# Expert pass and output stage: ring slots released by the result semaphore instead of the scatter semaphores, scatter indices copied to a buffer of their own, and the load and add schedule shifted

A Trainium2 kernel in raw Bass, reviewed for correctness before it was run.

## The reference

~~~python
import numpy as np
import jax
import jax.numpy as jnp
def _softmax(x, axis=-1):
    return jax.nn.softmax(x, axis=axis)
def _gelu(x):
    return jax.nn.gelu(x, approximate=True)
def _silu(x):
    return jax.nn.silu(x)
def _sigmoid(x):
    return jax.nn.sigmoid(x)
def _layernorm(x, axis=-1, eps=1e-05):
    m = jnp.mean(x, axis=axis, keepdims=True)
    v = jnp.var(x, axis=axis, keepdims=True)
    return (x - m) / jnp.sqrt(v + eps)
def _scatter_add(tgt, idx, src, axis=0):
    return tgt.at[idx].add(src)
def _segment_sum(src, seg, n):
    return jax.ops.segment_sum(src, seg, n)
kernel_name = 'mk_metaformer_d1_conv_nchw256_r4_6d8907'
def setup_inputs(seed: int=0):
    np.random.seed(seed)
    _w = jnp.asarray
    def _rec_inputs():
        import jax
        import jax.numpy as jnp
        _gk = jax.random.key(seed)
        x = -0.0002091 + 1 * jax.random.normal(jax.random.fold_in(_gk, 1), (32, 64, 56, 56), jnp.float32)
        return x
    x = _rec_inputs()
    def _L0_conv_setup():
        import jax, jax.numpy as jnp
        import numpy as np
        N, C, H, W = (32, 64, 56, 56)
        EPS = 1e-05
        def bin_act(x):
            return jnp.sign(x)
        def bin_weight(w):
            scale = jnp.mean(jnp.abs(w), axis=(1, 2, 3), keepdims=True)
            return jnp.sign(w) * scale
        def conv(x, w, stride, pad):
            return jax.lax.conv_general_dilated(x, w, (stride, stride), [(pad, pad), (pad, pad)], dimension_numbers=('NCHW', 'OIHW', 'NCHW'))
        def bn(x, gamma, beta, mean, var):
            c = lambda v: v[None, :, None, None]
            inv = gamma * jax.lax.rsqrt(var + EPS)
            return x * c(inv) + c(beta - mean * inv)
        def rprelu(x, move, slope, bias):
            c = lambda v: v[None, :, None, None]
            y = x + c(move)
            y = jnp.where(y > 0, y, c(slope) * y)
            return y + c(bias)
        key = jax.random.key(seed)
        ks = jax.random.split(key, 20)
        f = jnp.float32
        d = {}
        d['x'] = jax.random.normal(ks[0], (N, C, H, W), f)
        d['move1_bias'] = 0.01 * jax.random.normal(ks[1], (C,), f)
        d['w3'] = 0.1 * jax.random.normal(ks[2], (C, C, 3, 3), f)
        d['bn1_gamma'] = 1.0 + 0.1 * jax.random.normal(ks[3], (C,), f)
        d['bn1_beta'] = 0.1 * jax.random.normal(ks[4], (C,), f)
        d['bn1_mean'] = 0.1 * jax.random.normal(ks[5], (C,), f)
        d['bn1_var'] = jax.random.uniform(ks[6], (C,), f, 0.5, 1.5)
        d['prelu1_move'] = 0.01 * jax.random.normal(ks[7], (C,), f)
        d['prelu1_slope'] = 0.25 + 0.01 * jax.random.normal(ks[8], (C,), f)
        d['prelu1_bias'] = 0.01 * jax.random.normal(ks[9], (C,), f)
        d['move2_bias'] = 0.01 * jax.random.normal(ks[10], (C,), f)
        d['w_pw'] = 0.1 * jax.random.normal(ks[11], (C, C, 1, 1), f)
        d['bn2_gamma'] = 1.0 + 0.1 * jax.random.normal(ks[12], (C,), f)
        d['bn2_beta'] = 0.1 * jax.random.normal(ks[13], (C,), f)
        d['bn2_mean'] = 0.1 * jax.random.normal(ks[14], (C,), f)
        d['bn2_var'] = jax.random.uniform(ks[15], (C,), f, 0.5, 1.5)
        d['prelu2_move'] = 0.01 * jax.random.normal(ks[16], (C,), f)
        d['prelu2_slope'] = 0.25 + 0.01 * jax.random.normal(ks[17], (C,), f)
        d['prelu2_bias'] = 0.01 * jax.random.normal(ks[18], (C,), f)
        return d
    _L0_conv_all = _L0_conv_setup()
    _L0_conv_in = {k: v for k, v in _L0_conv_all.items() if k in ('move1_bias', 'w3', 'bn1_gamma', 'bn1_beta', 'bn1_mean', 'bn1_var', 'prelu1_move', 'prelu1_slope', 'prelu1_bias', 'move2_bias', 'w_pw', 'bn2_gamma', 'bn2_beta', 'bn2_mean', 'bn2_var', 'prelu2_move', 'prelu2_slope', 'prelu2_bias')}
    del _L0_conv_all
    def _L0_ffn_setup():
        import math
        import jax, jax.numpy as jnp
        import numpy as np
        CAPACITY_FACTOR = 1.25
        key = jax.random.key(seed)
        ks = jax.random.split(key, 5)
        B, L, D, F, E = (8, 2048, 64, 256, 8)
        h = jax.random.normal(ks[0], (B, L, D), dtype=jnp.float32)
        gate_w = jax.random.normal(ks[1], (D, E), dtype=jnp.float32) * 0.02
        gate_b = jnp.zeros((E,), dtype=jnp.float32)
        w1 = jax.random.normal(ks[2], (E, D, F), dtype=jnp.float32) * (1.0 / math.sqrt(D))
        b1 = jnp.zeros((E, F), dtype=jnp.float32)
        w2 = jax.random.normal(ks[3], (E, F, D), dtype=jnp.float32) * (1.0 / math.sqrt(F))
        b2 = jnp.zeros((E, D), dtype=jnp.float32)
        return {'h': h, 'gate_w': gate_w, 'gate_b': gate_b, 'w1': w1, 'b1': b1, 'w2': w2, 'b2': b2}
    _L0_ffn_all = _L0_ffn_setup()
    _L0_ffn_in = {k: v for k, v in _L0_ffn_all.items() if k in ('gate_w', 'gate_b', 'w1', 'b1', 'w2', 'b2')}
    del _L0_ffn_all
    return {'x': x, 'L0_conv_move1_bias': _L0_conv_in['move1_bias'], 'L0_conv_w3': _L0_conv_in['w3'], 'L0_conv_bn1_gamma': _L0_conv_in['bn1_gamma'], 'L0_conv_bn1_beta': _L0_conv_in['bn1_beta'], 'L0_conv_bn1_mean': _L0_conv_in['bn1_mean'], 'L0_conv_bn1_var': _L0_conv_in['bn1_var'], 'L0_conv_prelu1_move': _L0_conv_in['prelu1_move'], 'L0_conv_prelu1_slope': _L0_conv_in['prelu1_slope'], 'L0_conv_prelu1_bias': _L0_conv_in['prelu1_bias'], 'L0_conv_move2_bias': _L0_conv_in['move2_bias'], 'L0_conv_w_pw': _L0_conv_in['w_pw'], 'L0_conv_bn2_gamma': _L0_conv_in['bn2_gamma'], 'L0_conv_bn2_beta': _L0_conv_in['bn2_beta'], 'L0_conv_bn2_mean': _L0_conv_in['bn2_mean'], 'L0_conv_bn2_var': _L0_conv_in['bn2_var'], 'L0_conv_prelu2_move': _L0_conv_in['prelu2_move'], 'L0_conv_prelu2_slope': _L0_conv_in['prelu2_slope'], 'L0_conv_prelu2_bias': _L0_conv_in['prelu2_bias'], 'L0_ffn_gate_w': _L0_ffn_in['gate_w'], 'L0_ffn_gate_b': _L0_ffn_in['gate_b'], 'L0_ffn_w1': _L0_ffn_in['w1'], 'L0_ffn_b1': _L0_ffn_in['b1'], 'L0_ffn_w2': _L0_ffn_in['w2'], 'L0_ffn_b2': _L0_ffn_in['b2']}
def reference(x, L0_conv_move1_bias, L0_conv_w3, L0_conv_bn1_gamma, L0_conv_bn1_beta, L0_conv_bn1_mean, L0_conv_bn1_var, L0_conv_prelu1_move, L0_conv_prelu1_slope, L0_conv_prelu1_bias, L0_conv_move2_bias, L0_conv_w_pw, L0_conv_bn2_gamma, L0_conv_bn2_beta, L0_conv_bn2_mean, L0_conv_bn2_var, L0_conv_prelu2_move, L0_conv_prelu2_slope, L0_conv_prelu2_bias, L0_ffn_gate_w, L0_ffn_gate_b, L0_ffn_w1, L0_ffn_b1, L0_ffn_w2, L0_ffn_b2):
    import jax
    import jax.numpy as jnp
    def _L0_conv_ref(x, move1_bias, w3, bn1_gamma, bn1_beta, bn1_mean, bn1_var, prelu1_move, prelu1_slope, prelu1_bias, move2_bias, w_pw, bn2_gamma, bn2_beta, bn2_mean, bn2_var, prelu2_move, prelu2_slope, prelu2_bias):
        import jax, jax.numpy as jnp
        import numpy as np
        N, C, H, W = (32, 64, 56, 56)
        EPS = 1e-05
        def bin_act(x):
            return jnp.sign(x)
        def bin_weight(w):
            scale = jnp.mean(jnp.abs(w), axis=(1, 2, 3), keepdims=True)
            return jnp.sign(w) * scale
        def conv(x, w, stride, pad):
            return jax.lax.conv_general_dilated(x, w, (stride, stride), [(pad, pad), (pad, pad)], dimension_numbers=('NCHW', 'OIHW', 'NCHW'))
        def bn(x, gamma, beta, mean, var):
            c = lambda v: v[None, :, None, None]
            inv = gamma * jax.lax.rsqrt(var + EPS)
            return x * c(inv) + c(beta - mean * inv)
        def rprelu(x, move, slope, bias):
            c = lambda v: v[None, :, None, None]
            y = x + c(move)
            y = jnp.where(y > 0, y, c(slope) * y)
            return y + c(bias)
        out1 = x + move1_bias[None, :, None, None]
        out1 = conv(bin_act(out1), bin_weight(w3), 1, 1)
        out1 = bn(out1, bn1_gamma, bn1_beta, bn1_mean, bn1_var)
        out1 = x + out1
        out1 = rprelu(out1, prelu1_move, prelu1_slope, prelu1_bias)
        out2 = out1 + move2_bias[None, :, None, None]
        out2 = conv(bin_act(out2), bin_weight(w_pw), 1, 0)
        out2 = bn(out2, bn2_gamma, bn2_beta, bn2_mean, bn2_var)
        out2 = out2 + out1
        out2 = rprelu(out2, prelu2_move, prelu2_slope, prelu2_bias)
        return out2
    def _L0_ffn_ref(h, gate_w, gate_b, w1, b1, w2, b2):
        import math
        import jax, jax.numpy as jnp
        import numpy as np
        CAPACITY_FACTOR = 1.25
        B, L, D = h.shape
        E = gate_w.shape[1]
        T = B * L
        C = max(1, math.ceil(CAPACITY_FACTOR * T / E))
        x = h.reshape(T, D)
        logits = x @ gate_w + gate_b
        probs = jax.nn.softmax(logits, axis=-1)
        idx = jnp.argmax(probs, axis=-1)
        prb = jnp.take_along_axis(probs, idx[:, None], axis=1)[:, 0]
        one_hot = jax.nn.one_hot(idx, E, dtype=jnp.float32)
        pos = (jnp.cumsum(one_hot, axis=0) * one_hot).sum(-1).astype(jnp.int32) - 1
        kept = pos < C
        pos_safe = jnp.where(kept, pos, C)
        buf = jnp.zeros((E, C, D), dtype=h.dtype).at[idx, pos_safe].set(x, mode='drop')
        hmid = jax.nn.relu(jnp.einsum('ecd,edf->ecf', buf, w1) + b1[:, None, :])
        ybuf = jnp.einsum('ecf,efd->ecd', hmid, w2) + b2[:, None, :]
        pos_g = jnp.minimum(pos, C - 1)
        y_tok = ybuf[idx, pos_g] * (prb * kept)[:, None]
        y = y_tok.reshape(B, L, D)
        y = jnp.nan_to_num(y, nan=0.0, posinf=10000.0, neginf=-10000.0)
        return y
    def _gn(v, G=32, eps=1e-05):
        B_, C_, H_, W_ = v.shape
        g = v.reshape(B_, G, C_ // G, H_, W_)
        m = jnp.mean(g, axis=(2, 3, 4), keepdims=True)
        s = jnp.var(g, axis=(2, 3, 4), keepdims=True)
        return ((g - m) / jnp.sqrt(s + eps)).reshape(v.shape)
    def _ln_c(v, eps=1e-06):
        m = jnp.mean(v, axis=1, keepdims=True)
        s = jnp.var(v, axis=1, keepdims=True)
        return (v - m) / jnp.sqrt(s + eps)
    def _ln_t(v, eps=1e-05):
        m = jnp.mean(v, axis=-1, keepdims=True)
        s = jnp.var(v, axis=-1, keepdims=True)
        return (v - m) / jnp.sqrt(s + eps)
    def _to_tokens(v):
        B_, C_, H_, W_ = v.shape
        return v.reshape(B_, C_, H_ * W_).transpose(0, 2, 1)
    def _from_tokens(t, like):
        B_, C_, H_, W_ = like.shape
        return t.transpose(0, 2, 1).reshape(B_, C_, H_, W_)
    x = x + _L0_conv_ref(_ln_c(x), L0_conv_move1_bias, L0_conv_w3, L0_conv_bn1_gamma, L0_conv_bn1_beta, L0_conv_bn1_mean, L0_conv_bn1_var, L0_conv_prelu1_move, L0_conv_prelu1_slope, L0_conv_prelu1_bias, L0_conv_move2_bias, L0_conv_w_pw, L0_conv_bn2_gamma, L0_conv_bn2_beta, L0_conv_bn2_mean, L0_conv_bn2_var, L0_conv_prelu2_move, L0_conv_prelu2_slope, L0_conv_prelu2_bias)
    t = _to_tokens(x)
    t = t + _L0_ffn_ref(_ln_t(t), L0_ffn_gate_w, L0_ffn_gate_b, L0_ffn_w1, L0_ffn_b1, L0_ffn_w2, L0_ffn_b2)
    x = _from_tokens(t, x)
    return x
_drawn_inputs = setup_inputs
def setup_inputs(seed=0):
    import zlib
    import numpy as np
    out = dict(_drawn_inputs(seed))
    spreads = {'L0_ffn_gate_b': (0.0, 0.317), 'L0_ffn_b1': (0.0, 2.0), 'L0_ffn_b2': (0.0, 2.0)}
    factors = {'L0_conv_prelu1_move': 3.364,
     'L0_conv_prelu1_slope': 8.0,
     'L0_conv_prelu2_move': 8.0,
     'L0_conv_prelu2_slope': 8.0,
     'L0_conv_prelu2_bias': 39.21,
     'L0_conv_prelu1_bias': 6.01,
     'L0_conv_move2_bias': 5.892,
     'L0_conv_bn2_gamma': 4.224,
     'L0_ffn_gate_w': 2.8,
     'L0_ffn_w1': 4.812,
     'L0_ffn_w2': 3.33}
    for name, (base, spread) in spreads.items():
        noise = np.random.default_rng([zlib.crc32(name.encode()), seed]).standard_normal(out[name].shape)
        drawn = base * np.exp(spread * noise) if base else spread * noise
        out[name] = jnp.asarray(drawn.astype(out[name].dtype))
    for name, factor in factors.items():
        out[name] = (out[name] * factor).astype(out[name].dtype)
    return out
~~~

## The kernel before

This version passed the check below.

Parts that the change does not touch are left out, as marked.

~~~python
import concourse.bass as bass
from concourse import mybir
from contextlib import ExitStack
def metaformer_kernel(nc, x, move1, w3, g1, be1, mu1, va1, pm1, ps1, pb1, move2, w_pw,
                      g2, be2, mu2, va2, pm2, ps2, pb2, gate_w, gate_b, w1, b1, w2, b2, out):
    fp32, bf16 = mybir.dt.float32, mybir.dt.bfloat16
    i32, u32 = mybir.dt.int32, mybir.dt.uint32
    ALU, ACT, AX = mybir.AluOpType, mybir.ActivationFunctionType, mybir.AxisListType
    ds = bass.ds
    IMAGES, C, H, W = x.shape
    E, _, F = w1.shape
    HW = H * W
    PAIRS = IMAGES // 2
    P = 2 * C
    TOKENS = IMAGES * HW
    CAPACITY = -(-5 * TOKENS // (4 * E))
    CHUNK_ROWS = 8
    NCH = H // CHUNK_ROWS
    CW = CHUNK_ROWS * W
    TILES = -(-HW // P)
    LAST = HW - (TILES - 1) * P
    SLOTS = 2 * TILES
    assert 2 * LAST == P
    GROUP = 4
    RGROUP = 3
    NG = -(-TILES // RGROUP)
    ME = 2 * E
    GW = P + 2 * E
    HP, WP = H + 2, W + 2
    TAPS = 9
    XBUF, ZBUF = 4, 3
    GATE, TOKEN, KIND = P, P + 2, P + 3
    ROW = P + 4
    SUPER = 256
    SUB = SUPER // P
    TP = TOKENS // 2
    GROUPS = E * E
    NSUP = (TP + GROUPS * (SUPER - 1)) // SUPER
    BLOCKS0 = (HW + GROUPS * (SUPER - 1)) // SUPER
    BLOCKS1 = -(-HW // SUPER)
    BLOCKS = BLOCKS0 + BLOCKS1 * (PAIRS - 1)
    PACK = 1 << (HW + SUPER).bit_length()
    MID = 128
    assert NSUP - MID <= 256 and PACK * NSUP < 1 << 24
    HC = F // C
    KT = F // P
    WCOLS = F + 2 * KT * C + 2 * KT + 1
    W2_AT, B1_AT, B2_AT = F, F + 2 * KT * C, F + 2 * KT * C + 2 * KT
    RING = 8
    STRIDE = 12
    LOAD_AT, ADD_AT = 87, 90
    GROUPS_AT = (0, 1, 2, 3, 4, 5, 6)
    STORE_AT = (18, 19, 20, 21, 22, 23, 23)
    SIDE = 2 * STRIDE
    ROUNDS = 7
    assert SIDE % RING == 0 and LOAD_AT >= RING + BLOCKS0 - 1
    assert all(LOAD_AT + n * STRIDE - RING >= (HW * (n + 1) + GROUPS * (SUPER - 1)) // SUPER - 1 for n in range(2 * ROUNDS + 1))
    assert LOAD_AT + ROUNDS * SIDE <= NSUP and ADD_AT + ROUNDS * SIDE <= NSUP
    PIECES = (7, 6, 6, 6)
    assert sum(PIECES) == TILES and PIECES[0] * GROUPS + GROUPS <= 512
    FILL_ROW, OPEN_ROW = 32, 64
    KROWS = OPEN_ROW + 1
    piece_at = [sum(PIECES[:q]) for q in range(len(PIECES))]
    NPIECE = len(PIECES)
    EPS_C, EPS_T, EPS_BN = 1e-6, 1e-5, 1e-5
    LIMIT = 10000.0
    last_chunk = [min(((min((g + 1) * RGROUP * P, HW)) - 1) // CW, NCH - 1) for g in range(NG)]
    group_tiles = [list(range(g * RGROUP, min((g + 1) * RGROUP, TILES))) for g in range(NG)]
    assert group_tiles[-1] == [TILES - 1]
    scatters = [len(tiles) for tiles in group_tiles]
    group_slot = [min(c + 2, NCH + 1) for c in last_chunk]
    rows = nc.dram_tensor("pairs_by_group", (BLOCKS * SUPER, ROW), fp32).ap()
    done = nc.dram_tensor("results_by_pair", (TP, P), fp32).ap()
    wtab = nc.dram_tensor("weights_by_group", (GROUPS, P, WCOLS), fp32).ap()
    x2d = nc.dram_tensor("block_output", (PAIRS, P, HW), fp32).ap()
    x_v = x.rearrange("(n i) c h w -> n (i c) (h w)", i=2)
    out_v = out.rearrange("(n i) c h w -> n (i c) (h w)", i=2)
    PJ = 28
    PP = HW // PJ
    NG3 = PJ // GROUP
    done_v = done.rearrange("(n p j) c -> n p (j c)", p=PP, j=PJ)
    ctx = ExitStack()
    with ctx:
        def sb(name, shape, dt=fp32):
            return ctx.enter_context(nc.sbuf_tensor(name, shape, dt))
        def sem(name):
            return ctx.enter_context(nc.semaphore(name))
# ... lines 88 to 97 left out
        X = sb("X", [P, XBUF * HW])
        Z = sb("Z", [P, ZBUF * HW])
        S1 = sb("S1", [P, 2, HP, WP], bf16)
        X2 = sb("X2", [P, TILES * P])
        ROWS = sb("ROWS", [P, 2, TILES, ROW])
        SQ = sb("SQ", [P, 2, CW])
# ... lines 104 to 110 left out
        SSQ = sb("SSQ", [P, 2, SLOTS])
        SQR = sb("SQR", [P, 2, RGROUP, P])
        LOGS = sb("LOGS", [P, 2, SLOTS, E])
# ... lines 114 to 117 left out
        rowi, parti, owni = (sb(n, [P, TILES], i32) for n in ("rowi", "parti", "owni"))
        onegroup = sb("onegroup", [P, TILES, GROUPS], bf16)
        rowsel2 = sb("rowsel2", [P, PIECES[0], GROUPS])
        onenew = sb("onenew", [P, TILES, GROUPS], bf16)
        tile_tot2 = sb("tile_tot2", [KROWS, GROUPS], bf16)
        fill, opened, grown, added, upto, jump, every = (
            sb(n, [P, GROUPS]) for n in ("fill", "opened", "grown", "added", "upto", "jump", "every"))
        addi = sb("addi", [P, GROUPS], i32)
        newb = sb("newb", [P, GROUPS], bf16)
        used = sb("used", [P, 1])
        logit = sb("logit", [P, SLOTS, E])
# ... lines 129 to 134 left out
        tile_off = sb("tile_off", [SLOTS, SLOTS, E], bf16)
        idx = sb("idx", [P, 2, TILES], u32)
        base = sb("base", [P, E])
        tokf = sb("tokf", [P, TILES])
# ... lines 139 to 145 left out
        earlier = sb("earlier", [SLOTS, SLOTS], bf16)
        iota8 = sb("iota8", [P, E])
        earlier2 = sb("earlier2", [KROWS, TILES], bf16)
        at_tile = sb("at_tile", [P, 2 * TILES - 1], bf16)
        gw2 = sb("gw2", [P, E])
        gb = sb("gb", [P, E])
        WB = sb("WB", [P, TAPS + 1, P], bf16)
        W3 = part_of(X2, P, C * TAPS)
        ABSW = part_of(X2, P, C * TAPS)
        SW = part_of(X2, P, TAPS + 1, P)
        WPW = sb("WPW", [P, C])
        ABSP = sb("ABSP", [P, C])
        PARAMS = ("va1", "va2", "g1", "g2", "be1", "be2", "mu1", "mu2",
                  "pm1", "pm2", "pb1", "pb2", "ps1", "ps2", "move1", "move2")
        NPAR = len(PARAMS)
        PROWS = NPAR + E * HC + E
        prow = sb("prow", [PROWS, P])
        par = sb("par", [P, PROWS])
        cst = sb("cst", [P, 32])
        biasrow = sb("biasrow", [KROWS, RGROUP, GW], bf16)
        RT = part_of(X, P, RING, SUB, ROW)
        XT = sb("XT", [P, 2, SUPER])
        HB = part_of(X, P, 2, HC, SUPER)
        WR = part_of(X, P, RING, WCOLS)
        YS = sb("YS", [P, 2, SUPER])
        Y2 = sb("Y2", [P, SUB, P])
        SGN = sb("SGN", [P, SUB, P])
        FINITE = sb("FINITE", [P, SUB, P], i32)
        RES = part_of(X, P, RING, SUB, P)
        PAD = sb("PAD", [P, SUB, ROW])
        BB = sb("BB", [P, E, E, 2 * KT + 1])
        RX = ROWS[:].rearrange("p a k r -> p (a k r)")
        kinds = sb("kinds", [1, NSUP])
        bank = [ctx.enter_context(nc.psum_tensor(f"bank{n}", [P, 512], fp32)) for n in range(8)]
        CEN, VARP, CONV, PW, SPREAD, PRE = bank[0], bank[1], bank[2:4], bank[4], bank[5], bank[7]
        second = [g > 0 and group_slot[g] == group_slot[g - 1] for g in range(NG)]
        ROWP = [PRE if second[g] else bank[6] for g in range(NG)]
        TOT0, SUM0 = SLOTS * E, SLOTS * E + E
        TOT2, SUM2 = SUM0 + E, PIECES[0] * GROUPS
        s_param = sem("param_loaded")
        s_gate = sem("gate_loaded")
        s_w = sem("conv_weights_loaded")
        s_fill = sem("constants_filled")
        s_zero = sem("zeroed")
        s_absw = sem("abs_weights")
        s_sgn = sem("sign_weights")
        s_setp = sem("setup_products")
        s_setstep = sem("setup_step")
        s_setsd = sem("setup_sqrt")
        s_const = sem("channel_constants")
        s_x = [sem("x_even_loaded"), sem("x_odd_loaded")]
        s_cen = sem("centered")
        s_xc = sem("centered_copied")
        s_sq = sem("squared")
        s_vp = sem("variance_partial")
# ... lines 201 to 256 left out
        s_g = sem("gating_step")
        s_res = sem("result_ready")
        s_back = [sem(f"results_scattered_{k}") for k in range(RING)]
        s_rx = [sem("block_even_loaded"), sem("block_odd_loaded")]
        s_in3 = [sem("tokens_even_loaded"), sem("tokens_odd_loaded")]
# ... lines 262 to 266 left out
        FILLS = 25
        GATE_AT = 3 * P
        VAR_STEP = 3
        ROUTE_AT = (0, 0, 5, 10, 11, 15, 15, 22, 23, 24, 33)
        NROUTE = ROUTE_AT[-1]
        GSTEPS = 4
# ... lines 273 to 288 left out
        class Pair:
            def __init__(self, n, odd):
                self.n, self.odd = n, odd
            def x(self, c=0, width=HW):
                return ds((self.n % XBUF) * HW + c, width)
            def z(self, c=0, width=CW):
                return ds((self.n % ZBUF) * HW + c, width)
        def software_pipeline(eng, stage, constants=None):
            def run(i, odd):
# ... lines 298 to 311 left out
        def hidden(q):
            return (bank[2][:, 0:SUPER], bank[3][:, 0:SUPER], bank[2][:, SUPER:2 * SUPER], bank[4][:, 0:SUPER])[q]
        def image_bank(odd, g):
            return bank[1] if (odd + g) % 2 == 0 else bank[6]
# ... lines 316 to 320 left out
        WTAB_DMAS = E * (2 + 2 * KT) + 1
# ... lines 322 to 326 left out
        def _(pool):
# ... lines 328 to 365 left out
            step(pool.affine_select(out=earlier2[0:TILES, :], in_=earlier2[0:TILES, :], compare_op=ALU.is_gt, fill=0.0,
                                    base=0, pattern=[[1, TILES]], channel_multiplier=-1))
            step(pool.iota(PAD[:, :, TOKEN].bitcast(i32), pattern=[[0, SUB]], base=TP, channel_multiplier=0))
            assert n[0] == FILLS
            def add_block(p, j):
                wait_apart(pool, s_q2, p.n * NCH + j + 1)
# ... lines 372 to 377 left out
            def scatter_tiles(p, first, end):
                for k in range(first, end):
                    m = P if k < TILES - 1 else LAST
                    pool.indirect_dma_start(
                        rows, bass.IndirectOffsetOnAxis(ap=idx[0:m, p.odd, k:k + 1], axis=0),
                        ROWS[0:m, p.odd, k, :], None).then_inc(s_sc[p.odd][k // RGROUP], 16)
            def one_pass(con, rou, sca):
                for c in range(NCH):
                    late, j = (con, c - 1) if c else (rou, NCH - 1)
                    if late:
                        add_block(late, j)
                    if sca:
                        if c == 0:
                            wait_apart(pool, s_rr, sca.n + 1)
                            wait_apart(pool, s_pad, sca.n * (16 * NCH) + 16)
                        scatter_tiles(sca, c * TILES // NCH, (c + 1) * TILES // NCH)
            def run(i, odd):
                pick = lambda k: Pair(i + k, (odd + k) % 2) if not isinstance(i, int) or 0 <= i + k < PAIRS else None
                one_pass(pick(0), pick(-1), pick(-2))
            for i in range(4):
                run(i, i % 2)
            with pool.Fori(0, PAIRS // 2 - 2) as n_i:
                run(n_i * 2 + 4, 0)
                run(n_i * 2 + 5, 1)
            for i in range(PAIRS, PAIRS + 2):
                run(i, i % 2)
            def scatter_super(k, u):
                wait_apart(pool, s_res, k + 1)
                for j in range(SUB):
                    pool.indirect_dma_start(
                        done, bass.IndirectOffsetOnAxis(ap=RT[:, u, j, TOKEN:TOKEN + 1].bitcast(u32), axis=0),
                        RES[:, u, j, :], None, bounds_check=TP - 1, oob_is_err=False,
                    ).then_inc(s_back[u], 16)
            super_tiles(pool, 0, NSUP, scatter_super)
        @block.sync
        def _(sp):
            def load(n, j):
                c = slice(j * CW, (j + 1) * CW)
                sp.dma_start(X[:, Pair(n, n % 2).x(j * CW, CW)], x_v[n, :, c]).then_inc(s_x[n % 2], 16)
            def load_pair(n):
                for j in range(NCH):
                    load(n, j)
            load_pair(0)
            for k, ap in enumerate((va1, va2, g1, g2, be1, be2, mu1, mu2)):
                sp.dma_start(prow[k:k + 1, 0:C], ap.rearrange("(a c) -> a c", a=1)).then_inc(s_param, 16)
            sp.dma_start(prow[NPAR:NPAR + E * HC, 0:C], b1.rearrange("e (q m) -> (e q) m", m=C)).then_inc(s_param, 16)
            sp.dma_start(prow[NPAR + E * HC:PROWS, 0:C], b2).then_inc(s_param, 16)
            for k, ap in enumerate((pm1, pm2, pb1, pb2, ps1, ps2, move1, move2)):
                sp.dma_start(prow[8 + k:9 + k, 0:C], ap.rearrange("(a c) -> a c", a=1)).then_inc(s_param, 16)
            for h in range(2):
                sp.dma_start(gw2[h * C:h * C + C, :], gate_w).then_inc(s_gate, 16)
            sp.dma_start(gb[:, :], gate_b.rearrange("(a e) -> a e", a=1).to_broadcast([P, E])).then_inc(s_gate, 16)
            def load_block(q, odd, j):
                c = slice(odd * HW + j * CW, odd * HW + (j + 1) * CW)
                sp.dma_start(RX[:, c], x2d[ds(q, 1), :, j * CW:(j + 1) * CW].rearrange("a p m -> (a p) m")).then_inc(s_rx[odd], 16)
            load_pair(1)
            for k in (2, 3):
                sp.wait_ge(s_x[k % 2], 16 * NCH)
                load_pair(k)
            def clear_blocks(at, m):
                sp.dma_start(rows[at * SUPER:(at + m) * SUPER, :].rearrange("(b p j) c -> p b (j c)", p=P, j=SUB),
                             PAD[:].rearrange("p j c -> p (j c)").unsqueeze(1).to_broadcast([P, m, SUB * ROW])
                             ).then_inc(s_pad, 16)
            def clear_piece(n, j):
                first, end = (BLOCKS1 * (j + k) // NCH for k in range(2))
                clear_blocks(BLOCKS0 + (n - 1) * BLOCKS1 + first, end - first)
            def store_block(n, j):
                c = slice(j * CW, (j + 1) * CW)
                wait(sp, s_x2, n * NCH + j + 1)
                sp.dma_start(x2d[n, :, c], X2[:, c]).then_inc(s_x2s[j], 16)
            def group_weights(e, j):
# ... lines 449 to 452 left out
                if 2 <= j < 2 + 2 * KT:
                    t, h = (j - 2) // 2, j % 2
                    part = w2[e:e + 1, t * P:(t + 1) * P, :].to_broadcast([E, P, C])
                    at = W2_AT + (h * KT + t) * C
                    sp.dma_start(wtab[(slice(e * E, e * E + E), slice(e, GROUPS, E))[h], :, at:at + C], part).then_inc(s_wtab, 16)
            sp.wait_ge(s_fill, FILLS)
            clear_blocks(0, BLOCKS0)
            for n in range(PAIRS):
                for j in range(NCH):
                    store_block(n, j)
                    if n + XBUF < PAIRS:
                        load(n + XBUF, j)
                    if n + 1 < PAIRS:
                        if j == 0:
                            sp.wait_ge(s_pad, 16 + 16 * NCH * n)
                        clear_piece(n + 1, j)
                    if 1 <= n <= E:
                        group_weights(n - 1, j)
                if n == E + 1:
                    sp.wait_ge(s_bb, 1)
                    sp.dma_start(wtab[:, :, B1_AT:WCOLS].rearrange("g p w -> p g w"),
                                 BB[:].rearrange("p a b w -> p (a b) w")).then_inc(s_wtab, 16)
            for k in range(2):
                for g in range(NG):
                    sp.wait_ge(s_sc[k][g], 16 * scatters[g] * (PAIRS // 2))
            first_rows = rows[0:NSUP * SUPER, :].rearrange("(b r) c -> r c b", r=SUPER)
            sp.dma_start(kinds[:, :], first_rows[0, KIND:KIND + 1, :], allow_slow_non_contiguous=True).then_inc(s_kind, 16)
            def load_rows(k, u):
                sp.dma_start(RT[:, u], rows[ds(k * SUPER, SUPER), :].rearrange("(p j) c -> p j c", j=SUB)).then_inc(s_rt[u], 16)
            def load_weights(k, u):
                group = sp.value_load(kinds[0:1, ds(k, 1)].bitcast(i32), min_val=0, max_val=GROUPS - 1)
                sp.dma_start(WR[:, u], wtab[ds(group, 1)].rearrange("a p w -> (a p) w")).then_inc(s_rt[u], 16)
            def super_tile(k, u):
                wait(sp, s_back[u], (k - u) * (16 * SUB // RING))
                load_rows(k, u)
                load_weights(k, u)
            for u in range(RING):
                load_rows(u, u)
            sp.wait_ge(s_wtab, 16 * WTAB_DMAS)
            sp.wait_ge(s_kind, 16)
            for u in range(RING):
                load_weights(u, u)
            for j in range(NCH):
                sp.wait_ge(s_x2s[j], 16 * PAIRS)
                for odd in range(2):
                    load_block(odd, odd, j)
            def load3(q, odd, g):
                if g == 0:
                    wait(sp, s_c3, NG3 * (q - 1))
                w = GROUP * P
                sp.dma_start(T3(odd)[:, g * w:(g + 1) * w],
                             done_v[ds(q, 1), :, g * w:(g + 1) * w].rearrange("a p m -> (a p) m")).then_inc(s_in3[odd], 16)
            def reload(q, odd, j):
                if j == 0:
                    wait(sp, s_out[odd], (q - odd) * (8 * NCH))
                load_block(q, odd, j)
            def store3(q, odd, j):
                if j == 0:
                    wait(sp, s_c3, NG3 * (q + 1))
                c = slice(j * CW, (j + 1) * CW)
                sp.dma_start(out_v[ds(q, 1), :, c].rearrange("a p m -> (a p) m"),
                             RX[:, odd * HW + j * CW:odd * HW + (j + 1) * CW]).then_inc(s_out[odd], 16)
            def two_pairs(i, first=False):
                for r in range(SIDE):
                    k = LOAD_AT + r
                    super_tile(i * SIDE + k, k % RING)
                    for odd in range(2):
                        g = r - odd * STRIDE
                        if 0 <= g < NG3:
                            load3(i * 2 + odd, odd, g)
                            if not first:
                                reload(i * 2 + odd, odd, g)
                        for j in range(NCH):
                            at = STORE_AT[j] + odd * STRIDE
                            if r == at % SIDE and not (first and at >= SIDE):
                                store3(i * 2 + odd - at // SIDE * 2, odd, j)
            super_tiles(sp, RING, LOAD_AT, super_tile)
            two_pairs(0, True)
            with sp.Fori(0, ROUNDS - 1) as i_n:
                two_pairs(i_n + 1)
            q = 2 * ROUNDS
            super_tiles(sp, LOAD_AT + ROUNDS * SIDE, NSUP, super_tile)
            for j in range(NCH):
                load3(q, 0, j)
                reload(q, 0, j)
            for j in range(NCH):
                if STORE_AT[j] + STRIDE >= SIDE:
                    store3(q - 1, 1, j)
            for u in range(RING):
                sp.wait_ge(s_back[u], 16 * SUB * len(range(u, NSUP, RING)))
            for j in range(NCH):
                load3(q + 1, 1, j)
# ... lines 545 to 551 left out
        def _(pe):
# ... lines 553 to 557 left out
            def sign_weights():
# ... lines 559 to 561 left out
                for t0 in range(0, TAPS + 1, GROUP):
                    bk = (CONV[0], CONV[1], PW)[t0 // GROUP]
                    for t in range(t0, min(t0 + GROUP, TAPS + 1)):
                        last = nc.tensor.transpose(bk[:, (t - t0) * P:(t - t0 + 1) * P], SW[:, t, :], ident[:, :])
                    last.then_inc(s_setp, 1)
            def bias_row():
                pe.wait_ge(s_gw, 1)
# ... lines 569 to 580 left out
            def group_piece(p, q):
# ... lines 582 to 584 left out
                if q == 0:
                    mm(PRE[:, SUM2:SUM2 + GROUPS], ones[0:TILES, :], tile_tot2[0:TILES, :], start=True, stop=True)
                mm(PRE[:, 0:n * GROUPS], upper[:, :], onegroup[:, k0:k0 + n, :].rearrange("p k g -> p (k g)"),
                   start=True, stop=False)
                for k in range(n):
                    last = mm(PRE[:, k * GROUPS:(k + 1) * GROUPS],
                              earlier2[:, k0 + k:k0 + k + 1].to_broadcast([KROWS, P]), tile_tot2[:, :],
                              start=False, stop=k == n - 1)
                last.then_inc(s_pq, 1)
            def one_pass(cen, nor, con, rou):
                alone = not (nor or con)
                for c in range(NCH):
# ... lines 597 to 602 left out
                    if con:
                        wait(pe, s_s1, con.n * NCH + min(c + 2, NCH))
                        wait(pe, s_z1, con.n * NCH + c - 1)
                        for t in range(TAPS):
                            dy, dx = t // 3, t % 3
                            last = mm(CONV[(con.odd + c) % 2][:, 0:CW], WB[:, t, :],
                                      S1[:, con.odd, c * CHUNK_ROWS + dy:(c + 1) * CHUNK_ROWS + dy, dx:dx + W],
                                      start=t == 0, stop=t == TAPS - 1)
                        last.then_inc(s_cv, 1)
                    if rou and c == 4:
                        pe.wait_ge(s_oh, rou.n + 1)
                        for e in range(E):
                            last = mm(PRE[0:SLOTS, TOT0 + e:TOT0 + e + 1], onehot[:, :, e], ones[:, 0:1],
                                      start=True, stop=True)
                        last.then_inc(s_tt, 1)
                    if rou and c == 5:
                        pe.wait_ge(s_og, rou.n + 1)
                        pe.wait_ge(s_pb, rou.n + 1)
                        for k in range(TILES):
                            last = mm(PRE[0:TILES, TOT2:TOT2 + GROUPS], at_tile[:, TILES - 1 - k:2 * TILES - 1 - k],
                                      onegroup[:, k, :], start=k == 0, stop=k == TILES - 1)
                        last.then_inc(s_t2, 1)
                    if norm:
                        if c == 1:
# ... lines 627 to 633 left out
                    if for_rows:
                        for g in range(NG):
# ... lines 636 to 648 left out
                            for k in group_tiles[g]:
                                at = k % RGROUP * GW
                                last = mm(ROWP[g][:, at:at + GW], X2[:, k * P:(k + 1) * P],
                                          row_weights[:, :], start=False, stop=k == group_tiles[g][-1])
                            last.then_inc(s_tr, 1)
                    if rou and c in (5, 6):
                        group_piece(rou, 0 if c == 5 else 2)
# ... lines 656 to 673 left out
            PT, YT, YB = bank[0], bank[5], bank[7]
            def super_pass(k, ring, t=True, l1=True, l2=True, back=True):
                if t:
# ... lines 677 to 679 left out
                    for d in range(SUB):
                        last = nc.tensor.transpose(PT[:, d * P:(d + 1) * P], RT[:, u, d, 0:P], ident[:, :])
                    last.then_inc(s_pt, 1)
                if l1:
                    wait(pe, s_xt, k + 1)
# ... lines 685 to 690 left out
                if l2:
# ... lines 692 to 695 left out
                    for q in range(HC):
                        h = q % 2
                        at = W2_AT + (h * KT + q // 2) * C
                        last = mm(YT[h * C:h * C + C, 0:SUPER], WR[:, b, at:at + C], HB[:, b % 2, q, :],
                                  start=q < 2, stop=q >= HC - 2)
                    last.then_inc(s_y, 1)
                if back:
                    b = ring % 2
                    wait(pe, s_ys, k - 1)
                    wait_apart(pe, s_g, (k - 3) * GSTEPS + 1)
                    for d in range(SUB):
                        last = nc.tensor.transpose(YB[:, d * P:(d + 1) * P], YS[:, b, d * P:(d + 1) * P], ident[:, :])
                    last.then_inc(s_yb, 1)
            super_pass(-1, -1 % RING, l1=False, l2=False, back=False)
            super_pass(0, 0, l2=False, back=False)
            super_pass(1, 1, back=False)
            def image_group(q, odd, g):
# ... lines 713 to 715 left out
                for j in range(GROUP):
                    t = (g * GROUP + j) * P
                    last = nc.tensor.transpose(image_bank(odd, g)[:, j * PP:(j + 1) * PP], T3(odd)[:, t:t + P], ident[0:PP, 0:PP])
                last.then_inc(s_t3, 1)
            super_pass(2, 2)
            super_tiles(pe, 3, ADD_AT, super_pass)
# ... lines 722 to 739 left out
        def _(act):
            A = nc.scalar.activation
# ... lines 742 to 811 left out
            PT, YT = bank[0], bank[5]
            def super_pass(k, ring, t=True, h=True, y=True):
                if t:
                    b = (ring + 1) % 2
                    wait(act, s_pt, k + 2)
                    wait(act, s_h, HC * k)
                    A(XT[:, b, :], PT[:, 0:SUPER], ACT.Copy).then_inc(s_xt, 1)
                if h:
                    wait(act, s_y, k - 1)
                    for q in (1, 0, 2):
                        wait(act, s_h, HC * k + (2 if q == 1 else HC - 1))
                        at = B1_AT + q % 2 * KT + q // 2
                        last = A(HB[:, ring % 2, q, :], hidden(q), ACT.Relu, bias=WR[:, ring, at:at + 1])
                    last.then_inc(s_ha, 1)
                if y:
                    b = (ring - 1) % RING
# ... lines 828 to 839 left out
        def _(dve):
            V = nc.vector
# ... lines 842 to 922 left out
            def route(p, c):
# ... lines 924 to 967 left out
                if c == 4:
# ... lines 969 to 976 left out
                    V.tensor_scalar(ROWS[:, p.odd, :, KIND].bitcast(i32), chosen[:], float(E * E + E), None, ALU.add)
                    V.tensor_copy(ROWS[:, p.odd, :, TOKEN].bitcast(u32), tokf[:])
                    V.scalar_tensor_tensor(out=ROWS[:, p.odd, :, GATE:GATE + 2], in0=images(posn[:]), scalar=float(CAPACITY),
                                           in1=images(prob[:]), op0=ALU.is_lt, op1=ALU.mult)
                    V.tensor_scalar(tokf[:], tokf[:], float(HW), None, ALU.add)
                if c == 5:
                    dve.wait_ge(s_t2, p.n + 1)
                    V.tensor_copy(tile_tot2[FILL_ROW:FILL_ROW + 1, :], fill[FILL_ROW:FILL_ROW + 1, :])
                    V.tensor_scalar(tile_tot2[OPEN_ROW:KROWS, :], opened[OPEN_ROW:KROWS, :], -float(MID), None, ALU.add)
                    op(V.tensor_copy(tile_tot2[0:TILES, :], PRE[0:TILES, TOT2:TOT2 + GROUPS]), s_t2c)
                if c >= 6:
                    q = c - 6
                    n, k = PIECES[q], slice(piece_at[q], piece_at[q] + PIECES[q])
                    dve.wait_ge(s_pq, p.n * NPIECE + q + 1)
                    if q == 0:
                        V.tensor_tensor(grown[:], fill[:], PRE[:, SUM2:SUM2 + GROUPS], ALU.add)
                    op(V.tensor_tensor(rowsel2[:, 0:n, :], PRE[:, 0:n * GROUPS].rearrange("p (k g) -> p k g", g=GROUPS),
                                       onegroup[:, k, :], ALU.mult), s_pv)
                    dve.wait_ge(s_pv, p.n * NPIECE + q + 1)
                    op(V.tensor_reduce(rowid[:, k], rowsel2[:, 0:n, :], AX.X, ALU.add))
                    if q == 0:
                        op(V.tensor_scalar(addi[:], grown[:], -1.0, None, ALU.add))
                        op(V.tensor_scalar(addi[:], addi[:], SUPER.bit_length() - 1, None, ALU.arith_shift_right))
                        op(V.tensor_copy(added[:], addi[:]))
                        op(V.tensor_tensor_scan(upto[:], every[:], added[:], used[:, 0:1], ALU.mult, ALU.add))
                        op(V.scalar_tensor_tensor(out=newb[:], in0=upto[:], scalar=-float(MID), in1=added[:],
                                                  op0=ALU.add, op1=ALU.subtract), s_ng)
                        V.scalar_tensor_tensor(out=fill[:], in0=added[:], scalar=-float(SUPER), in1=grown[:],
                                               op0=ALU.mult, op1=ALU.add)
                        V.tensor_copy(used[:], upto[:, GROUPS - 1:GROUPS])
                        op(V.scalar_tensor_tensor(out=jump[:], in0=upto[:], scalar=-1.0, in1=opened[:],
                                                  op0=ALU.add, op1=ALU.subtract))
# ... lines 1009 to 1011 left out
                    if q == 1:
                        dve.wait_ge(s_ng, p.n + 1)
                        op(V.tensor_tensor(onenew[:], onegroup[:], newb[:, :].unsqueeze(1).to_broadcast([P, TILES, GROUPS]),
                                           ALU.mult), s_nb)
                    if q == NPIECE - 1:
# ... lines 1017 to 1023 left out
                        op(V.scalar_tensor_tensor(out=newid[:], in0=newid[:], scalar=float(MID - 1), in1=own[:],
                                                  op0=ALU.add, op1=ALU.subtract))
                        op(V.scalar_tensor_tensor(out=newid[:], in0=part[:], scalar=float(SUPER + 1), in1=newid[:],
                                                  op0=ALU.is_ge, op1=ALU.mult))
                        op(V.tensor_tensor(own[:], own[:], newid[:], ALU.add))
                        op(V.scalar_tensor_tensor(out=part[:], in0=own[:], scalar=float(SUPER), in1=part[:],
                                                  op0=ALU.mult, op1=ALU.add))
                        V.tensor_scalar(idx[:, p.odd, :], part[:], -1.0, None, ALU.add).then_inc(s_rr, 1)
                assert r[0] == ROUTE_AT[c + 1]
            def row_squares(p, g):
                dve.wait_ge(s_st, p.n * NG + g + 1)
# ... lines 1035 to 1087 left out
                                               op0=ALU.mult, op1=ALU.add).then_inc(s_q2, 1)
                    if for_rows:
                        for g in range(NG):
                            if group_slot[g] == rows_slot:
                                row_squares(for_rows, g)
                    if rou and c == 2:
                        route(rou, 1)
                    if rou and c in (4, 5, 6):
                        route(rou, {4: 4, 5: 6, 6: 9}[c])
            software_pipeline(dve, one_pass)
            YB = bank[7]
            def super_pass(k, ring, h=True, fin=True):
                if h:
                    wait(dve, s_h, HC * k + HC)
                    wait(dve, s_y, k - 1)
                    q = HC - 1
                    at = B1_AT + q % 2 * KT + q // 2
                    V.tensor_scalar(HB[:, ring % 2, q, :], hidden(q), WR[:, ring, at:at + 1],
                                    0.0, ALU.add, ALU.max).then_inc(s_hb, 1)
                if fin:
                    u = (ring - 2) % RING
                    g = [0]
                    def gstep(ins, wait=wait):
                        g[0] += 1
                        ins.then_inc(s_g, 1)
                        wait(dve, s_g, (k - 2) * GSTEPS + g[0])
                    wait_apart(dve, s_res, k - 2)
                    wait(dve, s_yb, k - 1)
                    gstep(V.tensor_tensor(Y2[:].rearrange("p j (h c) -> p j h c", h=2),
                                          YB[:, 0:SUB * P].rearrange("p (j h c) -> p j h c", j=SUB, h=2),
                                          RT[:, u, :, GATE:GATE + 2].unsqueeze(3).to_broadcast([P, SUB, 2, C]), ALU.mult))
                    V.tensor_scalar(FINITE[:], Y2[:], 0.0, 0.0, ALU.mult, ALU.is_equal)
                    gstep(V.tensor_scalar(SGN[:], Y2[:], 0.0, None, ALU.is_gt))
                    gstep(V.scalar_tensor_tensor(out=SGN[:], in0=Y2[:], scalar=0.0, in1=SGN[:], op0=ALU.is_lt, op1=ALU.subtract))
                    gstep(V.tensor_scalar(RES[:, u], SGN[:], -LIMIT, None, ALU.mult), wait_apart)
                    V.copy_predicated(RES[:, u], FINITE[:], Y2[:]).then_inc(s_res, 1)
                    assert g[0] == GSTEPS
            def add_group(q, odd, g):
                if g == 0:
                    wait_apart(dve, s_rx[odd], (q - odd) * (8 * NCH) + 16 * NCH)
                wait(dve, s_t3, q * NG3 + g + 1)
                part = RX[:, odd * HW:odd * HW + HW].rearrange("p (t j) -> p j t", j=PJ)[:, g * GROUP:(g + 1) * GROUP, :]
                V.scalar_tensor_tensor(out=part, in0=image_bank(odd, g)[:, 0:GROUP * PP].rearrange("p (j t) -> p j t", t=PP),
                                       scalar=col(CB), in1=part, op0=ALU.add, op1=ALU.add).then_inc(s_c3, 1)
            super_pass(0, 0, fin=False)
            super_pass(1, 1, fin=False)
            super_pass(2, 2)
            super_tiles(dve, 3, ADD_AT, super_pass)
            with dve.Fori(0, ROUNDS) as i_n:
                for r in range(SIDE):
                    k = ADD_AT + r
                    super_pass(i_n * SIDE + k, k % RING)
                    if r % STRIDE in GROUPS_AT:
                        add_group(i_n * 2 + r // STRIDE, r // STRIDE, GROUPS_AT.index(r % STRIDE))
            for k in range(ADD_AT + ROUNDS * SIDE, NSUP + 2):
                super_pass(k, k % RING, h=k < NSUP)
            for q in range(2 * ROUNDS, PAIRS):
                for g in range(NG3):
                    add_group(q, q % 2, g)
_INS = ['x', 'L0_conv_move1_bias', 'L0_conv_w3', 'L0_conv_bn1_gamma', 'L0_conv_bn1_beta', 'L0_conv_bn1_mean',
# ... lines 1148 to 1151 left out
def kernel(**inputs):
# ... lines 1153 to 1158 left out
    for name in _INS:
        a = _np.ascontiguousarray(inputs[name])
        arrays[f"in_{name}_dram"] = a
        args.append(nc.dram_tensor(f"in_{name}_dram", a.shape, _mybir.dt.from_np(a.dtype), kind="ExternalInput").ap())
    shape = inputs['x'].shape
    args.append(nc.dram_tensor("out_0_dram", shape, _mybir.dt.float32, kind="ExternalOutput").ap())
# ... lines 1165 to 1168 left out
~~~

## The change

The row and weight ring no longer waits for the scatter of a tile's results before the slot is loaded again. DVE copies the pair numbers into `PAIRNO`, so once `s_res` counts a tile its `RT` and `WR` slots are free and the loads can run ahead. The wait for the scatters moves to DVE, before it writes `RES` and `PAIRNO` again, and to `load3`, which asks through `results_back` for every tile that can hold its pair. `LOAD_AT`, `ADD_AT`, `LAG` and `GROUPS_AT` are set again to fit the longer distance.

~~~diff
--- before.py
+++ after.py
@@ -47,15 +47,15 @@
     WCOLS = F + 2 * KT * C + 2 * KT + 1
     W2_AT, B1_AT, B2_AT = F, F + 2 * KT * C, F + 2 * KT * C + 2 * KT
     RING = 8
     STRIDE = 12
-    LOAD_AT, ADD_AT = 87, 90
-    GROUPS_AT = (0, 1, 2, 3, 4, 5, 6)
+    LOAD_AT, ADD_AT, LAG = 91, 91, 13
+    GROUPS_AT = (4, 5, 6, 7, 8, 9, 10)
     STORE_AT = (18, 19, 20, 21, 22, 23, 23)
     SIDE = 2 * STRIDE
     ROUNDS = 7
-    assert SIDE % RING == 0 and LOAD_AT >= RING + BLOCKS0 - 1
-    assert all(LOAD_AT + n * STRIDE - RING >= (HW * (n + 1) + GROUPS * (SUPER - 1)) // SUPER - 1 for n in range(2 * ROUNDS + 1))
+    assert SIDE % RING == 0 and LOAD_AT >= LAG + BLOCKS0 - 1
+    assert all(LOAD_AT + n * STRIDE - LAG >= (HW * (n + 1) + GROUPS * (SUPER - 1)) // SUPER - 1 for n in range(2 * ROUNDS + 1))
     assert LOAD_AT + ROUNDS * SIDE <= NSUP and ADD_AT + ROUNDS * SIDE <= NSUP
     PIECES = (7, 6, 6, 6)
     assert sum(PIECES) == TILES and PIECES[0] * GROUPS + GROUPS <= 512
     FILL_ROW, OPEN_ROW = 32, 64
@@ -169,8 +169,9 @@
         WR = part_of(X, P, RING, WCOLS)
         YS = sb("YS", [P, 2, SUPER])
         Y2 = sb("Y2", [P, SUB, P])
         SGN = sb("SGN", [P, SUB, P])
+        PAIRNO = sb("PAIRNO", [P, RING, SUB], u32)
         FINITE = sb("FINITE", [P, SUB, P], i32)
         RES = part_of(X, P, RING, SUB, P)
         PAD = sb("PAD", [P, SUB, ROW])
         BB = sb("BB", [P, E, E, 2 * KT + 1])
@@ -404,9 +405,9 @@
             def scatter_super(k, u):
                 wait_apart(pool, s_res, k + 1)
                 for j in range(SUB):
                     pool.indirect_dma_start(
-                        done, bass.IndirectOffsetOnAxis(ap=RT[:, u, j, TOKEN:TOKEN + 1].bitcast(u32), axis=0),
+                        done, bass.IndirectOffsetOnAxis(ap=PAIRNO[:, u, j:j + 1], axis=0),
                         RES[:, u, j, :], None, bounds_check=TP - 1, oob_is_err=False,
                     ).then_inc(s_back[u], 16)
             super_tiles(pool, 0, NSUP, scatter_super)
         @block.sync
@@ -482,11 +483,15 @@
             def load_weights(k, u):
                 group = sp.value_load(kinds[0:1, ds(k, 1)].bitcast(i32), min_val=0, max_val=GROUPS - 1)
                 sp.dma_start(WR[:, u], wtab[ds(group, 1)].rearrange("a p w -> (a p) w")).then_inc(s_rt[u], 16)
             def super_tile(k, u):
-                wait(sp, s_back[u], (k - u) * (16 * SUB // RING))
+                wait(sp, s_res, k - RING + 1)
                 load_rows(k, u)
                 load_weights(k, u)
+            def results_back(q, odd):
+                last = LOAD_AT - LAG + odd * STRIDE
+                for u in range(RING):
+                    wait(sp, s_back[u], (q - odd) * (SIDE * 16 * SUB // RING // 2) + ((last - u) // RING + 1) * (16 * SUB))
             for u in range(RING):
                 load_rows(u, u)
             sp.wait_ge(s_wtab, 16 * WTAB_DMAS)
             sp.wait_ge(s_kind, 16)
@@ -497,8 +502,9 @@
                 for odd in range(2):
                     load_block(odd, odd, j)
             def load3(q, odd, g):
                 if g == 0:
+                    results_back(q, odd)
                     wait(sp, s_c3, NG3 * (q - 1))
                 w = GROUP * P
                 sp.dma_start(T3(odd)[:, g * w:(g + 1) * w],
                              done_v[ds(q, 1), :, g * w:(g + 1) * w].rearrange("a p m -> (a p) m")).then_inc(s_in3[odd], 16)
@@ -1111,12 +1117,14 @@
                         g[0] += 1
                         ins.then_inc(s_g, 1)
                         wait(dve, s_g, (k - 2) * GSTEPS + g[0])
                     wait_apart(dve, s_res, k - 2)
+                    wait_apart(dve, s_back[u], (k - 2 - u) * (16 * SUB // RING))
                     wait(dve, s_yb, k - 1)
                     gstep(V.tensor_tensor(Y2[:].rearrange("p j (h c) -> p j h c", h=2),
                                           YB[:, 0:SUB * P].rearrange("p (j h c) -> p j h c", j=SUB, h=2),
                                           RT[:, u, :, GATE:GATE + 2].unsqueeze(3).to_broadcast([P, SUB, 2, C]), ALU.mult))
+                    V.tensor_copy(PAIRNO[:, u, :], RT[:, u, :, TOKEN].bitcast(u32))
                     V.tensor_scalar(FINITE[:], Y2[:], 0.0, 0.0, ALU.mult, ALU.is_equal)
                     gstep(V.tensor_scalar(SGN[:], Y2[:], 0.0, None, ALU.is_gt))
                     gstep(V.scalar_tensor_tensor(out=SGN[:], in0=Y2[:], scalar=0.0, in1=SGN[:], op0=ALU.is_lt, op1=ALU.subtract))
                     gstep(V.tensor_scalar(RES[:, u], SGN[:], -LIMIT, None, ALU.mult), wait_apart)
~~~

## The check

The check is the build for the chip, then a run in the instruction-level simulator with its race detector on. The run must end, and the outputs must be finite and agree with the reference within bounds. The ways it can end:

A. it passes
B. a data race: two accesses to the same memory (SBUF, PSUM or DRAM) that nothing orders, a PSUM bank conflict among them
C. a semaphore race: a wait that different increments can meet, or an increment or clear that is not ordered with a wait and can change what the wait sees
D. deadlock or hang: instructions wait on each other for ever, whether the build finds the cycle, the simulator stops, or the run times out
E. NaN or inf turns up in an output or on the way
F. wrong values: finite, but they differ from the reference by more than the check allows
G. a read of memory that was never written or still holds another tile's data, or an access out of bounds
H. the build refuses the kernel: no space, an operand or instruction that the hardware rules do not allow, or a check of the builder such as low-precision accumulation
I. the chip stops the program with an error

## The review, before the run

Sizes: HW=3136, PAIRS=16, NSUP=259 (tiles 0..258), BLOCKS0=76, RING=8, SIDE=24, ROUNDS=7.

**Slot release, RT and WR.** `wait(sp, s_res, k - RING + 1)` asks for k-7, the count after tile k-8's `copy_predicated`. All reads of that slot come earlier: PE's transposes and both layers, the ACT and DVE biases, the gate multiply and the `PAIRNO` copy. The scatter no longer reads `RT`. Safe.

**RES and PAIRNO.** The scatter reads both after `wait_apart(pool, s_res, k + 1)`. DVE rewrites them only after `wait_apart(dve, s_back[u], (k - 2 - u) * (16 * SUB // RING))`. For tile t this is 32·(t-u)/8, every earlier scatter of the slot. Only one tile's two DMAs per slot can be in flight, so no other increments can meet the wait. The plain `PAIRNO` copy precedes the `s_res` increment on the same in-order engine, as `ROWS[..TOKEN]` does before `s_rr`.

**Index values.** The Trainium skill's VectorE page says integers pass through fp32 and are exact below 2^24. Pair numbers reach 50176. Safe.

**results_back.** The step is (q-odd)·48, or 96 per round: three tiles per slot at 32 each. The base covers tiles up to 78 + 12·odd. For q=14 it covers tile 246, and the second assert needs 246, so it holds exactly. For q=15 it covers 258; slot 2 gives 1056 and slot 3 gives 1024, equal to the final totals. The DRAM reads of `done` are ordered.

**Schedule between SP and DVE.** The seven `load3` calls go out at r=0..6 and the adds run at r=4..10. At r=6 SP needs s_res ≥ 90, which DVE reaches in pass 91, before the first add at 95. `store3` at r=18 needs adds that end in pass 101, and SP already holds s_res ≥ 102 there. The odd pair's stores at r=6..11 precede its reload at r=12. No cycle.

**Space.** `PAIRNO` is 64 bytes per partition. No fault expected.

**Upper end of the steady loop.** This place deserves the least trust. ADD_AT + ROUNDS·SIDE was 258 and is now 259, equal to NSUP. The assert allows `<= NSUP`, and DVE is content: its last loop pass is k=258 and its tail `range(259, 261)` finishes tiles 257 and 258.

PE looks one tile further ahead. `super_pass(-1, -1 % RING, l1=False, l2=False, back=False)` transposes tile 0, so stage `t` of pass k handles tile k+1. ACT agrees with `wait(act, s_pt, k + 2)`.

PE starts its steady loop at ADD_AT, after `super_tiles(pe, 3, ADD_AT, super_pass)`. If it runs 7·24 passes as DVE does, its last one is 91+144+23 = 258 and would transpose tile 259. Before the change the last one was 257, and tile 258 exists.

SP never loads tile 259. `two_pairs` ends at 258 and `super_tiles(sp, LOAD_AT + ROUNDS * SIDE, NSUP, super_tile)` is now empty. Slot 3 holds tiles 3, 11, ..., 251: 32 tiles of two DMAs, so `s_rt[3]` ends at 1024. The transpose of tile 259 would need 1056.

Stage `t` comes before `l1` in the pass, so PE would stop before layer 1 of tile 258. DVE would then wait for `s_h`, pool for `s_res`, and SP for the final `s_back` counts.

A Python flag inside a Fori body cannot switch `t` off for one trip, but a peeled last round would avoid this. The old constants gave no reason to peel. The PE loop body and its `s_rt` wait are not shown, so some doubt remains.

Chances: A 29%, B 4%, C 3%, D 57%, E 1%, F 2%, G 2%, H 2%, I 0%.

Forecast: D

## The result

The version deadlocked.

~~~text
DeadlockException: Deadlock detected!
simulate(): machine quiescent with 8 timeline(s) still parked — deadlock:
  core 0 I-1116: parked on SemWait { wait: SyncWait { sync_type: semaphore, id: 204, ant_name: Some("result_ready"), wait_mode: sem_ge_imm, wait_value: Some(257), wait_reg: None }, receive_overhead_ns: 8 }
  core 0 I-13188: parked on SemWait { wait: SyncWait { sync_type: semaphore, id: 197, ant_name: Some("hidden_done"), wait_mode: sem_ge_reg, wait_value: None, wait_reg: Some("DVE_tmp_13185") }, receive_overhead_ns: 11 }
  core 0 I-3505: parked on SemWait { wait: SyncWait { sync_type: semaphore, id: 205, ant_name: Some("results_scattered_0"), wait_mode: sem_ge_imm, wait_value: Some(1056), wait_reg: None }, receive_overhead_ns: 0 }
  core 0 I-7713: parked on SemWait { wait: SyncWait { sync_type: semaphore, id: 187, ant_name: Some("super_rows_loaded_3"), wait_mode: sem_ge_reg, wait_value: None, wait_reg: Some("PE_tmp_7600") }, receive_overhead_ns: 12 }
  core 0 I-9794: parked on SemWait { wait: SyncWait { sync_type: semaphore, id: 197, ant_name: Some("hidden_done"), wait_mode: sem_ge_imm, wait_value: Some(1034), wait_reg: None }, receive_overhead_ns: 8 }
  core 0 I-9796: parked on DeviceAcquire { device: Engine { engine: Activation, component: WAIT_STAGE }, role: OTHER, parts: DeviceParts { mask: 65535, mode: 0 } }
  core 0 I-9798: parked on DeviceAcquire { device: Engine { engine: Activation, component: WAIT_STAGE }, role: OTHER, parts: DeviceParts { mask: 65535, mode: 0 } }
  core 0 I-9800: parked on DeviceAcquire { device: Engine { engine: Activation, component: WAIT_STAGE }, role: OTHER, parts: DeviceParts { mask: 65535, mode: 0 } }
  The program has branches, so an instruction said to be still to come may never run.
  Core 0: PE is stuck at I-7713 (RegisterAlu, just before kernel.py:687): super_rows_loaded_3 (Sem187) is 1024 and must be >= 1056. Everything found on this core that adds to it has run; SP I-3225 (DMACopy, kernel.py:485) is the last in program order.
  Core 0: DVE is stuck at I-13188 (EventSemaphore, just before kernel.py:1111): hidden_done (Sem197) is 1032 and must be >= 1036. PE I-6913 (Matmult, kernel.py:695) adds 1 on each pass of its loop, and PE is stuck in that loop at I-7713; 99 more instructions would add to it.
  Core 0: SP is stuck at I-3505 (EventSemaphore, just after kernel.py:519): results_scattered_0 (Sem205) is 1024 and must be >= 1056. PL I-1117 (DMACopy, kernel.py:408) would add 16, but comes 1 instruction after I-1116, where PL is stuck; 1 more instruction would add to it.
[cut]
~~~

## The repair

A later version passed the same check. Against the failing version:

~~~diff
--- before.py
+++ after.py
@@ -42,26 +42,26 @@
     PACK = 1 << (HW + SUPER).bit_length()
     MID = 128
     assert NSUP - MID <= 256 and PACK * NSUP < 1 << 24
     HC = F // C
     KT = F // P
     WCOLS = F + 2 * KT * C + 2 * KT + 1
     W2_AT, B1_AT, B2_AT = F, F + 2 * KT * C, F + 2 * KT * C + 2 * KT
     RING = 8
     STRIDE = 12
-    LOAD_AT, ADD_AT, LAG = 91, 91, 13
-    GROUPS_AT = (4, 5, 6, 7, 8, 9, 10)
+    LOAD_AT, ADD_AT, LAG = 91, 90, 13
+    GROUPS_AT = (5, 6, 7, 8, 9, 10, 11)
     STORE_AT = (18, 19, 20, 21, 22, 23, 23)
     SIDE = 2 * STRIDE
     ROUNDS = 7
     assert SIDE % RING == 0 and LOAD_AT >= LAG + BLOCKS0 - 1
     assert all(LOAD_AT + n * STRIDE - LAG >= (HW * (n + 1) + GROUPS * (SUPER - 1)) // SUPER - 1 for n in range(2 * ROUNDS + 1))
-    assert LOAD_AT + ROUNDS * SIDE <= NSUP and ADD_AT + ROUNDS * SIDE <= NSUP
+    assert LOAD_AT + ROUNDS * SIDE <= NSUP and ADD_AT + ROUNDS * SIDE < NSUP
     PIECES = (7, 6, 6, 6)
     assert sum(PIECES) == TILES and PIECES[0] * GROUPS + GROUPS <= 512
     FILL_ROW, OPEN_ROW = 32, 64
     KROWS = OPEN_ROW + 1
     piece_at = [sum(PIECES[:q]) for q in range(len(PIECES))]
     NPIECE = len(PIECES)
     EPS_C, EPS_T, EPS_BN = 1e-6, 1e-5, 1e-5
     LIMIT = 10000.0
     last_chunk = [min(((min((g + 1) * RGROUP * P, HW)) - 1) // CW, NCH - 1) for g in range(NG)]
@@ -478,25 +478,25 @@
                     sp.wait_ge(s_sc[k][g], 16 * scatters[g] * (PAIRS // 2))
             first_rows = rows[0:NSUP * SUPER, :].rearrange("(b r) c -> r c b", r=SUPER)
             sp.dma_start(kinds[:, :], first_rows[0, KIND:KIND + 1, :], allow_slow_non_contiguous=True).then_inc(s_kind, 16)
             def load_rows(k, u):
                 sp.dma_start(RT[:, u], rows[ds(k * SUPER, SUPER), :].rearrange("(p j) c -> p j c", j=SUB)).then_inc(s_rt[u], 16)
             def load_weights(k, u):
                 group = sp.value_load(kinds[0:1, ds(k, 1)].bitcast(i32), min_val=0, max_val=GROUPS - 1)
                 sp.dma_start(WR[:, u], wtab[ds(group, 1)].rearrange("a p w -> (a p) w")).then_inc(s_rt[u], 16)
             def super_tile(k, u):
-                wait(sp, s_res, k - RING + 1)
+                wait_apart(sp, s_res, k - RING + 1)
                 load_rows(k, u)
                 load_weights(k, u)
             def results_back(q, odd):
                 last = LOAD_AT - LAG + odd * STRIDE
                 for u in range(RING):
-                    wait(sp, s_back[u], (q - odd) * (SIDE * 16 * SUB // RING // 2) + ((last - u) // RING + 1) * (16 * SUB))
+                    wait_apart(sp, s_back[u], (q - odd) * (SIDE * 16 * SUB // RING // 2) + ((last - u) // RING + 1) * (16 * SUB))
             for u in range(RING):
                 load_rows(u, u)
             sp.wait_ge(s_wtab, 16 * WTAB_DMAS)
             sp.wait_ge(s_kind, 16)
             for u in range(RING):
                 load_weights(u, u)
             for j in range(NCH):
                 sp.wait_ge(s_x2s[j], 16 * PAIRS)
                 for odd in range(2):
~~~

## Which parts matter

Each of these was run through the same check:

- only the part of the repair at lines 51 to 52 (from `LOAD_AT, ADD_AT, LAG = 91, 91, 13`) of the failing version: passed the check
- only the part of the repair at lines 58 to 58 (from `assert LOAD_AT + ROUNDS * SIDE <= NSUP and ADD_AT + ROUNDS * SIDE <= N`) of the failing version: was refused by the build ("AssertionError:  /   line 1173, in kernel: metaformer_kernel(nc, *args) /   line 58, in metaformer_kernel: assert LOAD_AT + ROUNDS * SIDE <= NSUP and ADD_AT + ROUNDS * SIDE < NSUP")
- only the part of the repair at lines 487 to 487 (from `wait(sp, s_res, k - RING + 1)`) of the failing version: deadlocked, as before
- only the part of the repair at lines 493 to 493 (from `wait(sp, s_back[u], (q - odd) * (SIDE * 16 * SUB // RING // 2) + ((las`) of the failing version: deadlocked, as before

## Why

**The fault.** The line `LOAD_AT, ADD_AT, LAG = 91, 91, 13` moves the start of the steady loop from pass 90 to pass 91. `ROUNDS` and `SIDE` stay at 7 and 24, so the loop now covers passes 91 to 91 + 168 - 1 = 258.

PE works one tile ahead. `super_pass(-1, -1 % RING, l1=False, l2=False, back=False)` transposes tile 0, so stage `t` of pass k takes tile k + 1. In pass 258 it asks for tile 259. `NSUP` is 259, so the last tile is 258. With the old value the loop ended at pass 257 and asked for tile 258, which exists.

The guard `ADD_AT + ROUNDS * SIDE <= NSUP` accepts 259. It leaves no room for the tile looked ahead.

**The numbers.**
- Each tile adds 32 to its slot's semaphore: 16 from `load_rows` and 16 from `load_weights`.
- Tile 259 would use slot 259 mod 8 = 3. That slot's real tiles are 3, 11, ..., 251, which is 32 tiles and 1024 increments.
- A 33rd tile would bring the count to 1056. The tool says that `super_rows_loaded_3` is 1024 and must be 1056, and that everything which adds to it has run.

**How the rest stops.** In code order, `if t:` comes before `if l1:` in PE's pass. PE parks in the transpose stage and never issues layer 1 of tile 258.
- `hidden_done` therefore stays at 4 × 258 = 1032.
- ACT waits for 1034, which is `HC * k + 2` for k = 258.
- DVE waits for 1036, which is `HC * k + HC`. That wait precedes the `fin` part of the same pass, which would finish tile 256.
- Pool therefore waits for `result_ready` 257 before it scatters tile 256.
- SP has passed all its loads of rows and weights and stands at the waits for the final `s_back` counts. Slot 0 needs 33 × 32 = 1056 and has 1024, because tile 256 is missing.

This is no closed circle of engines. PE waits for a load that the program does not contain, and the others wait on PE directly or in turn.

**The repair.** Lines 51 to 52 alone passed the check. They return `ADD_AT` to 90, so the loop ends at pass 257 and its last transpose is tile 258. The extra transpose is gone, so this is a cure.

The same part moves `GROUPS_AT` up by one. The adds therefore stay at the same pass numbers: 91 + 4 = 95 and 90 + 5 = 95. `LOAD_AT` stays at 91, so the later loading schedule survives.

The stricter assert, `ADD_AT + ROUNDS * SIDE < NSUP`, refused the build when applied alone, since 259 < 259 is false. It cures nothing, but it turns this hang into a build error.

The two changes from `wait` to `wait_apart` on SP have no part in the fault. Each alone deadlocked as before, and the version with only lines 51 to 52 passed without them.

**Not settled.** `ADD_AT = 90` with the old `GROUPS_AT` was not run, so whether the shift of `GROUPS_AT` is also needed is open. PE's steady loop and its `s_rt` wait lie in lines left out. That PE's loop has the same bounds as DVE's is inferred from the tool's numbers and from its statement that PE is stuck in a loop.

## On a chip

A chip would hang too: nothing in the program adds the missing 32 to the slot's semaphore, and PE cannot pass its wait. This rests on the code and the tool's count, and the Trainium skill's page on debugging hangs lists unsatisfiable semaphore waits as a cause of kernel hangs.

## The review in hindsight

The forecast was right, and so was the cause. The deciding step was to treat the loop's end separately for each engine: "PE looks one tile further ahead", followed by "its last one is 91+144+23 = 258 and would transpose tile 259". DVE's own bounds were consistent, so stopping there would have cleared the change.

The review then counted the slot ("`s_rt[3]` ends at 1024. The transpose of tile 259 would need 1056"), and the tool printed the same two numbers. The chain through `s_h`, `s_res` and `s_back` also matched.

The remaining 29% on a pass came from PE's loop being left out, which the review said openly. The check found no fault in the new semaphore waits that it had cleared: the run with only lines 51 to 52 repaired passed with them unchanged.

## What to carry to other kernels

When a change moves the start of a fixed-length software-pipelined loop, recompute the last index of every stage on every engine, with its look-ahead, and compare it with the last item that is really produced. An assert on the loop's bound must include the deepest look-ahead: here `<= NSUP` let the hang through, and `< NSUP` refused the same constants at build time. Count a ring slot's total increments over the whole run against the largest wait on it, because a wait one item past the end hangs for ever.
